# A change to a kernel

A Trainium2 kernel in raw Bass. Each change is traced through the code before it is run; then its result is given, and at the end why.

## The inputs

From the reference program:

~~~python
kernel_name = 'mk_gnn_ffn_d2_gnn_r8_d0b781'
~~~

The reference program's inputs, by name, type and shape:

~~~text
x: float32 [2500, 256]
src: int32 [80000]
dst: int32 [80000]
edge_type_8: int32 [80000]
L0_gnn_basis: float32 [4, 256, 256]
L0_gnn_comp: float32 [8, 4]
L0_gnn_loop_weight: float32 [256, 256]
L0_gnn_bias_param: float32 [256]
L0_ffn_attention_mask: float32 [8, 1, 1, 512]
L0_ffn_wr: float32 [256, 1]
L0_ffn_br: float32 [1]
L0_ffn_w1: float32 [256, 1024]
L0_ffn_b1: float32 [1024]
L0_ffn_w2: float32 [1024, 256]
L0_ffn_b2: float32 [256]
L1_gnn_g0: float32 [256]
L1_gnn_b0: float32 [256]
L1_gnn_W1a: float32 [256, 256]
L1_gnn_b1a: float32 [256]
L1_gnn_g1: float32 [256]
L1_gnn_bt1: float32 [256]
L1_gnn_W1b: float32 [256, 256]
L1_gnn_b1b: float32 [256]
L1_gnn_W2a: float32 [256, 256]
L1_gnn_b2a: float32 [256]
L1_gnn_g2: float32 [256]
L1_gnn_bt2: float32 [256]
L1_gnn_W2b: float32 [256, 256]
L1_gnn_b2b: float32 [256]
L1_ffn_sW1: float32 [256, 256]
L1_ffn_sb1: float32 [256]
L1_ffn_sW2: float32 [256, 128]
L1_ffn_sb2: float32 [128]
L1_ffn_sW3: float32 [128, 256]
L1_ffn_sb3: float32 [256]
L1_ffn_eW1: float32 [4, 256, 128]
L1_ffn_eb1: float32 [4, 128]
L1_ffn_eW2: float32 [4, 128, 64]
L1_ffn_eb2: float32 [4, 64]
L1_ffn_eW3: float32 [4, 64, 256]
L1_ffn_eb3: float32 [4, 256]
L1_ffn_gW: float32 [256, 4]
L1_ffn_gb: float32 [4]
~~~

## The kernel

This version passes the check below. Parts that the changes do not touch are left out, as marked.

~~~python
from contextlib import ExitStack
import concourse.bass as bass
from concourse import mybir
F32 = mybir.dt.float32
BF16 = mybir.dt.bfloat16
I32 = mybir.dt.int32
U16 = mybir.dt.uint16
ALU = mybir.AluOpType
ACT = mybir.ActivationFunctionType
AX = mybir.AxisListType.X
P = 128
N = 2500
D = 256
KD = D // P
E = 80000
TP = 125
NT = N // TP
TG = 4
G = NT // TG
GN = TP * TG
CH = E // P
CJ = CH // TP
U = 4
PAD = CH + 2 * U
R = 8
NB = 4
H = 1024
HM = H // P
KEEP = 1249
EPS = 1e-5
NE = 4
EH1, EH2 = 128, 64
FAR = 4096.0
PARTS = 3
EXACT = 254.0
AB = 5
TB = 8
BLOCKS = [(0, 8), (8, 16), (16, 20)]
class Count:
    def __init__(self, sem):
        self.sem, self.base, self.k, self.reg, self.per = sem, 0, 0, None, 0
    def step(self, ins):
        ins.then_inc(self.sem, 1)
        self.k += 1
        return self.at(self.k)
    def at(self, k):
        return self.base + k if self.reg is None else self.reg * self.per + (self.base + k)
    def enter(self, reg, per):
        self.base, self.k, self.reg, self.per = self.base + self.k, 0, reg, per
    def leave(self, trips):
        assert self.k == self.per, (self.k, self.per)
        self.base, self.k, self.reg = self.base + trips * self.per, 0, None
def gnn_ffn_kernel(nc, a, out, h_table, x_table):
    with ExitStack() as ctx:
        def sb(name, shape, dt=F32):
            return ctx.enter_context(nc.sbuf_tensor(name, shape, dt))
        def sem(name):
            return ctx.enter_context(nc.semaphore(name))
        bank = [ctx.enter_context(nc.psum_tensor(f"bank{i}", [P, 512], F32)) for i in range(8)]
        bank16 = [b[:, :].bitcast(BF16) for b in bank]
        class Area:
            def __init__(self, name, words):
                self.t, self.words, self.n = sb(name, [P, words]), words, 0
            def take(self, words, parts=P, dt=None):
                v = self.t[0:parts, self.n:self.n + words]
                self.n += words
                assert self.n <= self.words, (self.n, self.words)
                return v if dt is None else v.bitcast(dt)
            def anew(self, at=0):
                self.n = at
                return self
        NH = N // 2
        X = sb("X", [TP, NT, D])
        adj = Area("adj", NT * NH)
# ... lines 75 to 80 left out
        zeros = sb("zeros", [P, P], BF16)
        node_no = sb("node_no", [P, NT * P], U16)
# ... lines 83 to 87 left out
        earlier = sb("earlier", [TP, TG * NE * NE])
        src_of = sb("src_of", [P, PAD], I32)
        dst_of = sb("dst_of", [P, PAD])
        rng = sb("rng", [1, 2 * NT], I32)
        slot = sb("slot", [P, U], I32)
        stats = sb("stats", [TP, TG, 6])
        mv = sb("mv", [TP, TG, 2])
# ... lines 95 to 126 left out
        near = adj.take(CH, NT)
        chunk_no = adj.take(CH, NT)
        bias_row = adj.take(D, 1)
        nrm = low.anew(4100).take(TG * D, TP).rearrange("p (t d) -> p t d", t=TG)
        hot_src = rows.anew().take(U * NH, P, BF16).rearrange("p (u n) -> p u n", u=U)
        mid.anew()
        abf = mid.take(NH, TP, BF16)
        over_junk = mid.take(NH, TP, BF16)
        msg = mid.take(U * D).rearrange("p (u d) -> p u d", u=U)
        onehot = mid.take(U * P).rearrange("p (u n) -> p u n", u=U)
        hot16 = mid.take(U * P // 2, P, BF16).rearrange("p (u n) -> p u n", u=U)
        hrow_of = mid.take(PAD, P, I32)
        agg = low.anew().take(NT * D, TP).rearrange("p (t d) -> p t d", t=NT)
        AT = adj.anew().take(NT * NH, TP, BF16).rearrange("p (t n) -> p t n", t=NT)
        at_flat = adj.anew().take(NT * NH, TP, BF16)
        XT = rows.anew().take(KD * N).rearrange("p (k n) -> p k n", k=KD)
        mid.anew()
        WB = mid.take(N)
# ... lines 145 to 153 left out
        Y = rows.anew().take(NT * D, TP).rearrange("p (t d) -> p t d", t=NT)
        Ys = mid.anew().take(PARTS * NT * D // 2, TP, BF16).rearrange("p (s t d) -> p s t d", s=PARTS, t=NT)
        ZT = mid.anew().take(KD * N).rearrange("p (k n) -> p k n", k=KD)
# ... lines 157 to 186 left out
        consts = sem("consts")
# ... lines 188 to 190 left out
        spread_ok, spread_bc, lohi_ok, lohi_t, rng_ok = (sem(n) for n in (
            "spread_ok", "spread_bc", "lohi_ok", "lohi_t", "rng_ok"))
# ... lines 193 to 196 left out
        hst_dma = [sem(f"hst_dma{i}") for i in range(2)]
        used, hot, slot_ok = sem("used"), sem("hot"), sem("slot_ok")
        gathered = [sem(f"gathered{u}") for u in range(U)]
        tile_sum, tile_read, a_read, over_ok, at_t, at_ev, at_ok = (sem(n) for n in (
            "tile_sum", "tile_read", "a_read", "over_ok", "at_t", "at_ev", "at_ok"))
        split_a, split_d, u_mm, u_act, u_dve = (sem(n) for n in ("split_a", "split_d", "u_mm", "u_act", "u_dve"))
        over_max_ok, over_mm, flag_ok = sem("over_max_ok"), sem("over_mm"), sem("flag_ok")
        few_table, few_dma, few_slot, few_used, few_made, few_sum, few_read, few_t, few_ev, few_xt = (sem(n) for n in (
# ... lines 205 to 207 left out
        f1, f1e, f2, f2e = sem("f1"), sem("f1e"), sem("f2"), sem("f2e")
# ... lines 209 to 215 left out
        LN = {"stage0": 0, "stage1": 1, "stage2": 2, "stage3": 3}
        @block.sync
        def _(sp):
            def node_dma(dst, src, lo, hi, s):
                sp.dma_start(dst(0, lo), src(0, lo)).then_inc(s, 16)
                sp.dma_start(dst(lo, hi), src(lo, hi)).then_inc(s, 16)
# ... lines 222 to 243 left out
            sp.sem_inc(table_ok, 1)
            sp.wait_ge(at_ok, 1)
            sp.dma_start(w1, a["L0_ffn_w1"].rearrange("(k p) n -> p k n", p=P)).then_inc(ld_ffn, 16)
            sp.dma_start(w2, a["L0_ffn_w2"].rearrange("(k p) n -> p k n", p=P)).then_inc(ld_ffn, 16)
            sp.dma_start(b2_row, a["L0_ffn_b2"].unsqueeze(0)).then_inc(ld_ffn, 16)
            sp.wait_ge(f2e, 2 + NT)
            for i, name in enumerate(("L1_gnn_W1a", "L1_gnn_W1b", "L1_gnn_W2a", "L1_gnn_W2b")):
                sp.dma_start(gw[:, i, :, :], a[name].rearrange("(k p) n -> p k n", p=P)).then_inc(ld_gin, 16)
            for dst, name in ((b1b_row, "L1_gnn_b1b"), (b2b_row, "L1_gnn_b2b")):
                sp.dma_start(dst, a[name].unsqueeze(0)).then_inc(ld_gin, 16)
            sp.wait_ge(flag_ok, 1)
            inexact = sp.value_load(flag[0:1, 0:1], min_val=0, max_val=1)
# ... lines 256 to 282 left out
        def _(pool):
            pool.memset(ident[:, :], 0.0).then_inc(consts, 1)
            pool.memset(ones[:, :], 1.0).then_inc(consts, 1)
            pool.memset(zeros[:, :], 0.0).then_inc(consts, 1)
            pool.memset(m_exact[:, :], -EXACT).then_inc(consts, 1)
            pool.memset(half[:, :], -0.5).then_inc(consts, 1)
            pool.memset(tri[:, :], 1.0).then_inc(consts, 1)
            pool.memset(earlier[:, :], 1.0).then_inc(consts, 1)
            pool.memset(dst_of[:, CH:PAD], -1.0).then_inc(consts, 1)
            pool.memset(src_of[:, CH:PAD], 0).then_inc(consts, 1)
            pool.memset(hrow_of[:, CH:PAD], 0).then_inc(consts, 1)
            pool.iota(node_no[:, :], pattern=[[1, NT * P]], base=0, channel_multiplier=0,
                      allow_small_or_imprecise_dtypes=True).then_inc(consts, 1)
            pool.iota(chunk_no, pattern=[[1, CH]], base=0, channel_multiplier=0,
                      allow_small_or_imprecise_dtypes=True).then_inc(consts, 1)
            pool.iota(tile_lo[:, :], pattern=[[1, 1]], base=0, channel_multiplier=TP,
                      allow_small_or_imprecise_dtypes=True).then_inc(consts, 1)
            pool.iota(tile_hi[:, :], pattern=[[1, 1]], base=TP, channel_multiplier=TP,
                      allow_small_or_imprecise_dtypes=True).then_inc(consts, 1)
            pool.wait_ge(consts, 14)
            pool.affine_select(out=ident[:, :], in_=ident[:, :], compare_op=ALU.not_equal, fill=1.0,
                               base=0, pattern=[[-1, P]], channel_multiplier=1).then_inc(consts, 1)
            pool.affine_select(out=tri[:, :], in_=tri[:, :], compare_op=ALU.is_gt, fill=0.0,
                               base=0, pattern=[[-1, TP]], channel_multiplier=1).then_inc(consts, 1)
            pool.affine_select(out=earlier[:, :].rearrange("p (t e j) -> p t e j", t=TG, e=NE),
                               in_=earlier[:, :].rearrange("p (t e j) -> p t e j", t=TG, e=NE),
                               compare_op=ALU.is_gt, fill=0.0, base=0,
                               pattern=[[0, TG], [1, NE], [-1, NE]], channel_multiplier=0).then_inc(consts, 1)
            def col(dst, name, **kw):
                pool.dma_start(dst, a[name].rearrange("(m p) -> p m", **kw)).then_inc(ld_small, 16)
# ... lines 313 to 322 left out
            def ln_root(g, ln):
                pool.wait_ge(ln_var, g + (ln * G + 1))
                pool.tensor_tensor(rstd[:, :], veps[:, :], half[0:TP, 0:TG], ALU.pow).then_inc(ln_rstd, 1)
# ... lines 326 to 328 left out
            pool.reg_mov(sent, 0)
            pool.wait_ge(rng_ok, 1)
            with pool.Fori(0, NT) as t:
                first = pool.value_load(rng[0:1, bass.ds(t, 1)], min_val=0, max_val=CH - 1)
                end = pool.value_load(rng[0:1, bass.ds(t + NT, 1)], min_val=1, max_val=CH + U)
                with pool.Fori(first, end, U) as c:
                    n = pool.snap(sent, min_val=0, max_val=NT * PAD)
                    for u in range(U):
                        pool.wait_ge(slot_ok, n + (u + 1))
                        pool.sem_inc(pool_passed, 1)
                        pool.wait_ge(table_ok, 1)
                        pool.indirect_dma_start(msg[:, u, :], None, h_table,
                                                bass.IndirectOffsetOnAxis(slot[:, u:u + 1], 0)).then_inc(gathered[u], 16)
                    pool.reg_add(sent, sent, U)
            with pool.Fori(0, G) as g:
# ... lines 344 to 354 left out
            for times in range(3):
# ... lines 356 to 359 left out
                with pool.If(inexact > 0):
                    pool.wait_ge(few_table, 1 + times)
                    with pool.Fori(0, NT) as t:
                        first = pool.value_load(rng[0:1, bass.ds(t, 1)], min_val=0, max_val=CH - 1)
                        end = pool.value_load(rng[0:1, bass.ds(t + NT, 1)], min_val=1, max_val=CH + U)
                        with pool.Fori(first, end, U) as c:
                            n = pool.snap(sent, min_val=0, max_val=2 * NT * PAD)
                            for u in range(U):
                                pool.wait_ge(few_slot, n + (u + 1))
                                pool.sem_inc(pool_passed, 1)
                                pool.wait_ge(few_table, 1 + times)
                                pool.indirect_dma_start(few_msg[:, u, :], None, x_table,
                                                        bass.IndirectOffsetOnAxis(slot[:, u:u + 1], 0)).then_inc(few_landed[u], 16)
                            pool.reg_add(sent, sent, U)
            pool.wait_ge(ld_moe, 16 * 10)
# ... lines 375 to 379 left out
        def _(dve):
            order = Count(dve_order)
            def link(ins):
                dve.wait_ge(dve_order, order.step(ins))
# ... lines 384 to 387 left out
            nc.vector.scalar_tensor_tensor(out=edge_f[:, 1, :], in0=edge_f[:, 0, :], scalar=float(R),
                                           in1=edge_f[:, 1, :], op0=ALU.mult, op1=ALU.add).then_inc(edges_f, 1)
            targets = edge_f[:, 2, :].rearrange("p (j e) -> p j e", j=CJ)
            order.step(nc.vector.tensor_reduce(cmax[:, 0, :], targets, AX, ALU.max))
            link(nc.vector.tensor_reduce(cmax[:, 1, :], targets, AX, ALU.min))
            dve.wait_ge(consts, 17)
            order.step(nc.vector.tensor_copy(ident16[:, :], ident[:, :]))
            for i in range(2):
                nc.vector.tensor_tensor(
                    spread[:, i, :].rearrange("p (q j) -> p q j", j=CJ),
                    ident[0:TP, 0:TP].unsqueeze(2).to_broadcast([TP, TP, CJ]),
                    cmax[:, i, :].unsqueeze(1).to_broadcast([TP, TP, CJ]), ALU.mult).then_inc(spread_ok, 1)
            for i, dst in enumerate((src_of, hrow_of, dst_of)):
                dve.wait_ge(edges_t, i + 1)
                v = dst[:, 0:CH].rearrange("p (q j) -> p j q", j=CJ)
                nc.vector.tensor_copy(v[:, 0:4, :], bank[2 * i][:, 0:4 * TP].rearrange("p (j q) -> p j q", j=4)).then_inc(edges_ev, 1)
                nc.vector.tensor_copy(v[:, 4, :], bank[2 * i + 1][:, 0:TP]).then_inc(edges_ev, 1)
            for i, (limit, op, far, red) in enumerate(((tile_lo, ALU.is_lt, FAR, ALU.min), (tile_hi, ALU.is_ge, -FAR, ALU.max))):
# ... lines 406 to 414 left out
            nc.vector.scalar_tensor_tensor(out=lohi[:, 1:2], in0=lohi[:, 0:1], scalar=float(U + 1), in1=lohi[:, 1:2],
                                           op0=ALU.add, op1=ALU.max).then_inc(lohi_ok, 1)
            dve.wait_ge(lohi_t, 1)
            dve.wait_ge(edges_ev, 6)
            nc.vector.tensor_copy(rng[:, :], bank[2][0:1, 0:2 * NT]).then_inc(rng_ok, 1)
            dve.wait_ge(ld_w0, 64)
            for b in range(NB):
                for r in range(R):
# ... lines 423 to 426 left out
                    else:
                        dve.wait_ge(dve_order, order.at(order.k - R + 1))
                        order.step(nc.vector.scalar_tensor_tensor(out=w, in0=basis[:, b, :, :], scalar=c, in1=w,
                                                                  op0=ALU.mult, op1=ALU.add))
            dve.wait_ge(dve_order, order.at(order.k))
            dve.sem_inc(w0_ok, 1)
            def layernorm(g, ln):
                for j in range(TG):
                    s = order.step(nc.vector.bn_stats(stats[:, j, :], X[:, bass.ds(g * TG + j, 1), :].rearrange("p a d -> p (a d)")))
                dve.wait_ge(dve_order, s)
                dve.sem_inc(dve_passed, 1)
                for j in range(TG):
                    s = order.step(nc.vector.bn_aggr(mv[:, j, :], stats[:, j, :]))
                dve.wait_ge(dve_order, s)
                nc.vector.tensor_scalar(veps[:, :], mv[:, :, 1], EPS, None, ALU.add).then_inc(ln_var, 1)
                dve.wait_ge(ln_rstd, g + (ln * G + 1))
                dve.wait_ge(ln_t, g + (ln * G + 1))
                if ln == 3:
                    dve.wait_ge(ln_kept, 1 + 2 * G)
                elif ln:
                    dve.wait_ge(ln_kept, g + ((ln - 1) * G + 1))
                for j in range(TG):
                    nc.vector.tensor_scalar(nrm[:, j, :], X[:, bass.ds(g * TG + j, 1), :].rearrange("p a d -> p (a d)"),
                                            mv[:, j, 0:1], rstd[:, j:j + 1], ALU.subtract, ALU.mult).then_inc(ln_nrm, 1)
            dve.wait_ge(ld_x, 32)
            LN_STEPS = 2 * TG
            with dve.Fori(0, G) as g:
                order.enter(g, LN_STEPS)
                layernorm(g, 0)
                for j in range(TG):
# ... lines 457 to 461 left out
                    xt = X[:, bass.ds(g * TG + j, 1), :].rearrange("p a d -> p (a d)")
                    nc.vector.tensor_tensor(xt, xt, bank[6][0:TP, 0:D], ALU.add).then_inc(h_dve, 1)
            order.leave(G)
            made = dve.alloc_register("made")
            dve.reg_mov(made, 0)
            dve.wait_ge(rng_ok, 1)
            with dve.Fori(0, NT) as t:
                first = dve.value_load(rng[0:1, bass.ds(t, 1)], min_val=0, max_val=CH - 1)
                end = dve.value_load(rng[0:1, bass.ds(t + NT, 1)], min_val=1, max_val=CH + U)
                with dve.Fori(first, end, U) as c:
                    n = dve.snap(made, min_val=0, max_val=NT * PAD)
                    for u in range(U):
                        dve.wait_ge(used, n + (u + 1))
                        nc.vector.tensor_copy(slot[:, u:u + 1], hrow_of[:, bass.ds(c + u, 1)]).then_inc(slot_ok, 1)
                        targets = node_no[:, bass.ds(t * TP, P)]
                        nc.vector.tensor_scalar(hot16[:, u, :], targets, dst_of[:, bass.ds(c + u, 1)], None, ALU.is_equal).then_inc(hot, 1)
                        nc.vector.tensor_scalar(hot_src[:, u, :], node_no[:, 0:N], src_of[:, bass.ds(c + u, 1)], None, ALU.is_equal).then_inc(hot, 1)
                        nc.vector.tensor_scalar(onehot[:, u, :], targets, dst_of[:, bass.ds(c + u, 1)], None, ALU.is_equal).then_inc(hot, 1)
                    dve.reg_add(made, made, U)
            dve.wait_ge(h_dve, 3 + 3 * NT)
            dve.wait_ge(tile_read, 1 + NT)
            link(nc.vector.tensor_tensor(X[:, :, :], X[:, :, :], agg, ALU.add))
            dve.wait_ge(at_ev, 2 + len(BLOCKS) * NT)
            step = N + TP
            own = at_flat[:, 0:(NT - 1) * step].rearrange("p (t q) -> p t q", q=step)[:, :, 0:TP]
            last = at_flat[:, (NT - 1) * step:NT * N]
            nc.vector.tensor_tensor(own, own, ident16[0:TP, 0:TP].unsqueeze(1).to_broadcast([TP, NT - 1, TP]), ALU.add).then_inc(at_ok, 1)
            nc.vector.tensor_tensor(last, last, ident16[0:TP, 0:TP], ALU.add).then_inc(at_ok, 1)
            dve.wait_ge(over_ok, 1 + NT)
            nc.vector.tensor_reduce(over_max[:, :], over[:, :], AX, ALU.max).then_inc(over_max_ok, 1)
            dve.wait_ge(over_mm, 1)
# ... lines 493 to 511 left out
            for t in range(NT):
# ... lines 513 to 520 left out
                if t:
                    dve.wait_ge(dve_order, order.at(order.k - 2))
                s = order.step(nc.vector.scalar_tensor_tensor(out=rank_tri, in0=WB[0:TP, at:at + TP], scalar=w,
                                                              in1=tri[:, :], op0=ALU.is_equal, op1=ALU.mult,
# ... lines 525 to 529 left out
                                                op0=ALU.is_lt, op1=ALU.mult))
            with dve.Fori(0, G) as g:
                for j in range(TG):
                    dve.wait_ge(f2, g * TG + (j + 1))
                    xt = X[:, bass.ds(g * TG + j, 1), :].rearrange("p a d -> p (a d)")
                    nc.vector.scalar_tensor_tensor(out=xt, in0=bank[4 + j % 2][0:TP, 0:D],
                                                   scalar=gate_w[:, bass.ds(g * TG + j, 1)], in1=xt,
                                                   op0=ALU.mult, op1=ALU.add).then_inc(f2e, 1)
            dve.wait_ge(f2e, 2 + NT)
            with dve.Fori(0, G) as g:
                order.enter(g, LN_STEPS)
                layernorm(g, 2)
# ... lines 542 to 546 left out
            def bn_affine(i_gamma, i_beta, times):
                for k in range(KD):
                    s = order.step(nc.vector.bn_aggr(bn_mv[:, k, :], bn_st[:, k, :, :].rearrange("p g s -> p (g s)")))
                dve.wait_ge(dve_order, s)
                nc.vector.tensor_scalar(bn_ve[:, :], bn_mv[:, :, 1], EPS, None, ALU.add).then_inc(bn_ve_ok, 1)
                dve.wait_ge(bn_rs_ok, times)
                link(nc.vector.tensor_tensor(bn_sc[:, :], bn_rs[:, :], gin_col[:, i_gamma, :], ALU.mult))
                link(nc.vector.tensor_tensor(bn_ms[:, :], bn_mv[:, :, 0], bn_sc[:, :], ALU.mult))
                link(nc.vector.tensor_tensor(bn_bi[:, :], gin_col[:, i_beta, :], bn_ms[:, :], ALU.subtract))
# ... lines 556 to 564 left out
            for h, (lo, hi) in enumerate(((0, NT // 2), (NT // 2, NT))):
                link(nc.vector.tensor_tensor(Y[:, lo:hi, :], Y[:, lo:hi, :],
                                             bn_row[:, 0:D].unsqueeze(1).to_broadcast([TP, NT // 2, D]), ALU.mult))
                nc.vector.tensor_tensor(Y[:, lo:hi, :], Y[:, lo:hi, :],
                                        bn_row[:, D:2 * D].unsqueeze(1).to_broadcast([TP, NT // 2, D]), ALU.add).then_inc(y_ok, 1)
            dve.wait_ge(y_ok, 2)
            for layer in range(2):
                with dve.If(inexact > 0):
                    dve.wait_ge(at_ok, 2)
                    with dve.Fori(0, NT) as t:
                        first = dve.value_load(rng[0:1, bass.ds(t, 1)], min_val=0, max_val=CH - 1)
                        end = dve.value_load(rng[0:1, bass.ds(t + NT, 1)], min_val=1, max_val=CH + U)
                        with dve.Fori(first, end, U) as c:
                            n = dve.snap(made, min_val=0, max_val=2 * NT * PAD)
                            for u in range(U):
                                dve.wait_ge(few_used, n + (u + 1))
                                nc.vector.tensor_copy(slot[:, u:u + 1], src_of[:, bass.ds(c + u, 1)]).then_inc(few_slot, 1)
                                nc.vector.tensor_scalar(few_hot[:, u, :], node_no[:, bass.ds(t * TP, P)],
                                                        dst_of[:, bass.ds(c + u, 1)], None, ALU.is_equal).then_inc(few_made, 1)
                            dve.reg_add(made, made, U)
                        dve.wait_ge(few_sum, t + (layer * NT + 1))
                        dve.wait_ge(few_t, t + (layer * NT + 1))
                        yt = Y[:, bass.ds(t, 1), :].rearrange("p a d -> p (a d)")
                        nc.vector.tensor_tensor(few_tile, yt, bank[0][0:TP, 0:D], ALU.add).then_inc(few_read, 1)
                with dve.Else():
                    for h in range(2):
# ... lines 591 to 619 left out
            def v3(i):
                return small[:, i, :].rearrange("p (t e) -> p t e", t=TG)
            def over_e(col):
                return col.unsqueeze(2).to_broadcast([TP, TG, NE])
# ... lines 624 to 664 left out
        def _(act):
            def ln_copy(g, ln, dst):
                act.wait_ge(ln_t, g + (ln * G + 2))
                for k in range(KD):
                    nc.scalar.activation(dst(k), bank[k][:, 0:GN], ACT.Copy).then_inc(ln_ev, 1)
            with act.Fori(0, G) as g:
                ln_copy(g, 0, lambda k: pT0[:, k, :])
                for j in range(TG):
                    act.wait_ge(hst_free, g * TG + (j + 1))
                    for b in (0, 1):
                        act.wait_ge(h_mm, g * (5 * TG) + (5 * j + b + 1))
                        nc.scalar.activation(hst[:, j % 2, b * 512:(b + 1) * 512], bank[2 + b][0:TP, :], ACT.Copy).then_inc(h_act, 1)
            act.wait_ge(consts, 17)
            with act.Fori(0, NT) as t:
                act.wait_ge(tile_sum, t + 1)
                nc.scalar.activation(agg[:, bass.ds(t, 1), :].rearrange("p a d -> p (a d)"), bank[0][0:TP, 0:D], ACT.Copy).then_inc(tile_read, 1)
                act.wait_ge(at_t, t * len(BLOCKS) + 1)
                act.wait_ge(over_ok, t + 1)
                for i in range(AB):
                    nc.scalar.activation(abf[:, i * GN:(i + 1) * GN], bank[1 + i][0:TP, 0:GN], ACT.Copy).then_inc(a_read, 1)
                act.wait_ge(a_read, t * AB + 2 * AB)
                nc.scalar.activation(over_junk, abf, ACT.Relu, bias=m_exact[0:TP, :],
                                     accum_out=over[:, bass.ds(t, 1)]).then_inc(over_ok, 1)
                for b, (lo, hi) in enumerate(BLOCKS):
                    act.wait_ge(at_t, t * len(BLOCKS) + (b + 2))
                    nc.scalar.activation(AT[:, lo:hi, bass.ds(t * TP, TP)],
                                         bank16[6 + b % 2][0:TP, :].rearrange("p (s n) -> p s n", n=P)[:, 0:hi - lo, 0:TP],
                                         ACT.Copy).then_inc(at_ev, 1)
            act.wait_ge(ld_small, 16 * 15)
            with act.Fori(0, G) as g:
# ... lines 695 to 765 left out
        def _(pe):
# ... lines 767 to 774 left out
            pe.sem_inc(hst_free, 2)
            pe.sem_inc(tile_read, 1)
            pe.sem_inc(f1e, 4)
            pe.sem_inc(f2e, 2)
            pe.sem_inc(c1e, KD)
            pe.sem_inc(c2e, 2)
            pe.sem_inc(a_read, AB)
            pe.sem_inc(over_ok, 1)
            pe.sem_inc(at_t, 1)
            pe.sem_inc(at_ev, 2)
# ... lines 785 to 789 left out
            pe.sem_inc(wb_ok, 1)
            pe.wait_ge(consts, 17)
            pe.wait_ge(edges_f, 1)
            for i in range(3):
# ... lines 794 to 810 left out
            def ln_transposes(g, ln, ev_before):
                pe.wait_ge(ln_nrm, g * TG + (ln * NT + TG))
                if ev_before is not None:
                    pe.wait_ge(ln_ev, ev_before)
                for k in range(KD):
                    for j in range(TG):
                        last = nc.tensor.transpose(bank[k][:, j * TP:(j + 1) * TP], nrm[:, j, k * P:(k + 1) * P], ident[0:TP, 0:TP])
                last.then_inc(ln_t, 1)
# ... lines 819 to 836 left out
            pe.reg_mov(summed, 1)
            landed = pe.alloc_register("landed")
            pe.reg_mov(landed, 16)
            def chunks(t, start):
                n = pe.snap(summed, min_val=1, max_val=NT * PAD)
                l = pe.snap(landed, min_val=16, max_val=16 * NT * PAD)
                for u in range(U):
                    new = start and u == 0
                    pe.wait_ge(hot, (n - 1) * 3 + (3 * u + 2))
                    for i in range(AB):
                        if new:
                            pe.wait_ge(a_read, t * AB + (i + 1))
                        mm(bank[1 + i][:, 0:GN], hot16[:, u, :], hot_src[:, u, i * GN:(i + 1) * GN],
                           start=new, stop=True, skip_group_check=True)
                    if new:
                        pe.wait_ge(tile_read, t + 1)
                    pe.wait_ge(hot, (n - 1) * 3 + (3 * u + 3))
                    pe.wait_ge(gathered[u], l)
                    mm(bank[0][:, 0:D], onehot[:, u, :], msg[:, u, :], start=new, stop=True,
                       skip_group_check=True).then_inc(used, 1)
                pe.reg_add(summed, summed, U)
                pe.reg_add(landed, landed, 16)
            def transpose_rows(t):
                pe.wait_ge(a_read, t * AB + 2 * AB)
                for b, (lo, hi) in enumerate(BLOCKS):
                    pe.wait_ge(at_ev, t * len(BLOCKS) + (b + 1))
                    for s in range(lo, hi):
                        last = nc.tensor.transpose(bank16[6 + b % 2][0:TP, (s - lo) * P:(s - lo) * P + TP],
                                                   abf[:, s * TP:(s + 1) * TP], ident16[0:TP, 0:TP])
                    last.then_inc(at_t, 1)
            def tile(t, before):
                first = pe.value_load(rng[0:1, bass.ds(t, 1)], min_val=0, max_val=CH - 1)
                end = pe.value_load(rng[0:1, bass.ds(t + NT, 1)], min_val=1, max_val=CH + U)
                chunks(t, True)
                if before:
                    transpose_rows(t - 1)
                with pe.Fori(first + U, end, U):
                    chunks(t, False)
                mm(bank[0][:, 0:2], zeros[:, :], zeros[:, 0:2], start=False, stop=True, skip_group_check=True).then_inc(tile_sum, 1)
            pe.wait_ge(h_act, 2 + 2 * NT)
            pe.wait_ge(h_dve, 3 + 3 * NT)
# ... lines 878 to 881 left out
            pe.wait_ge(over_max_ok, 1)
            pe.wait_ge(at_ev, 2 + len(BLOCKS) * NT)
            mm(bank[7][0:1, 0:1], over_max[:, :], ones[0:TP, 0:1], start=True, stop=True).then_inc(over_mm, 1)
            pe.wait_ge(flag_ok, 1)
            inexact = pe.value_load(flag[0:1, 0:1], min_val=0, max_val=1)
# ... lines 887 to 899 left out
            with pe.Fori(0, G) as g:
# ... lines 901 to 905 left out
                    last.then_inc(f1, 1)
                pe.wait_ge(f1e, g * HM + (HM + 4))
                for j in range(TG):
                    pe.wait_ge(f2e, g * TG + (j + 1))
                    o = bank[4 + j % 2][0:TP, 0:D]
                    for m in range(HM):
                        mm(o, hT[:, m, j * TP:(j + 1) * TP], w2[:, m, :], start=(m == 0), stop=False)
                    mm(o, ones[0:1, 0:TP], b2_row, start=False, stop=True).then_inc(f2, 1)
            with pe.Fori(0, G) as g:
                ln_transposes(g, 2, g * KD + 2 * KD * G)
# ... lines 916 to 919 left out
            pe.wait_ge(ld_gin, 96)
            for layer in range(2):
                def few_round(new):
                    n = pe.snap(summed, min_val=1, max_val=2 * NT * PAD)
                    l = pe.snap(landed, min_val=16, max_val=2 * 16 * NT * PAD)
                    for u in range(U):
                        pe.wait_ge(few_made, n + u)
                        pe.wait_ge(few_landed[u], l)
                        mm(bank[0][:, 0:D], few_hot[:, u, :], few_msg[:, u, :], start=new and u == 0, stop=True,
                           skip_group_check=True).then_inc(few_used, 1)
                    pe.reg_add(summed, summed, U)
                    pe.reg_add(landed, landed, 16)
                with pe.If(inexact > 0):
                    pe.wait_ge(ln_ev, 3 * KD * G)
                    with pe.Fori(0, NT) as t:
                        first = pe.value_load(rng[0:1, bass.ds(t, 1)], min_val=0, max_val=CH - 1)
                        end = pe.value_load(rng[0:1, bass.ds(t + NT, 1)], min_val=1, max_val=CH + U)
                        pe.wait_ge(few_read, t + (layer * NT + 1))
                        few_round(True)
                        with pe.Fori(first + U, end, U):
                            few_round(False)
                        mm(bank[0][:, 0:2], zeros[:, :], zeros[:, 0:2], start=False, stop=True,
                           skip_group_check=True).then_inc(few_sum, 1)
                        pe.wait_ge(few_read, t + (layer * NT + 2))
                        pe.wait_ge(few_ev, t + (layer * NT + 1))
# ... lines 945 to 952 left out
                        def neighbours(s, start):
                            for part in range(PARTS):
                                for i in range(AB):
                                    if start and part == 0 and f == 1 and i >= 3:
                                        pe.wait_ge(u_act, layer * 6 + 1)
                                        pe.wait_ge(u_dve, layer * 4 + 1)
                                    w = Ys[:, part, bass.ds(s, 1), f * P:(f + 1) * P].rearrange("p a n -> p (a n)")
                                    v = AT[:, bass.ds(s, 1), i * GN:(i + 1) * GN].rearrange("p a n -> p (a n)")
                                    last = mm(bank[(5 * f + i) % 8][:, 0:GN], w, v, start=start and part == 0, stop=True,
                                              skip_group_check=True)
                            last.then_inc(u_mm, 1)
# ... lines 964 to 1020 left out
GATE_STEPS = 15
_INS = ["x", "src", "dst", "edge_type_8", "L0_gnn_basis", "L0_gnn_comp", "L0_gnn_loop_weight", "L0_gnn_bias_param",
# ... lines 1023 to 1027 left out
def kernel(**inputs):
# ... lines 1029 to 1034 left out
    for name in _INS:
        v = _np.ascontiguousarray(inputs[name])
        arrays[f"in_{name}"] = v
        args[name] = nc.dram_tensor(f"in_{name}", v.shape, _mybir.dt.from_np(v.dtype), kind="ExternalInput").ap()
    out = nc.dram_tensor("out_dram", (N, D), _mybir.dt.float32, kind="ExternalOutput").ap()
    h_table = nc.dram_tensor("h_table", (N * R, D), _mybir.dt.float32, kind="Internal").ap()
    x_table = nc.dram_tensor("x_table", (N, D), _mybir.dt.float32, kind="Internal").ap()
# ... lines 1042 to 1045 left out
~~~

## The check

Each version is built for the chip and then run in the instruction-level simulator with its race detector on. The run must end, and the outputs must be finite and agree with the reference within bounds. A version can fail by a data race, a semaphore race, a deadlock, NaN or inf, wrong values, a read of memory that it has not written, or a refusal by the build. The simulator fills memory that was never written with NaN and refuses most reads of bytes that still belong to an earlier tile. The race detector takes semaphore waits and drains, with what follows from them, as order. Queue order serves between TensorE's matmuls and transposes, except in the row-tile case below; on another engine it does not order a compute instruction's write after an earlier compute instruction's read, whatever the distance. It also counts as data races, when nothing orders them, two engines on one PSUM bank and 32-partition quadrant, reads included; two matmuls from different row tiles of one tiling mode into one bank and quadrant; and two Pool instructions in which different Q7 cores both read or both write the same 16 partitions, the cores being counted from each operand's start partition. A wait on an engine's compute instruction covers its earlier compute instructions. Most reads of SBUF or PSUM bytes last written under another tensor's name are refused, padding included.

## Change 1, to the kernel above

~~~diff
--- before.py
+++ after.py
@@ -21,7 +21,8 @@
 CH = E // P
 CJ = CH // TP
 U = 4
-PAD = CH + 2 * U
+PRE = U
+PAD = PRE + CH + 2 * U
 R = 8
 NB = 4
 H = 1024
@@ -33,6 +34,7 @@
 FAR = 4096.0
 PARTS = 3
 EXACT = 254.0
+AB_ACT, AB_DVE = (0, 2, 4), (1, 3)
 AB = 5
 TB = 8
 BLOCKS = [(0, 8), (8, 16), (16, 20)]
@@ -88,7 +90,7 @@
         earlier = sb("earlier", [TP, TG * NE * NE])
         src_of = sb("src_of", [P, PAD], I32)
         dst_of = sb("dst_of", [P, PAD])
-        rng = sb("rng", [1, 2 * NT], I32)
+        rng = sb("rng", [1, 3 * NT], I32)
         slot = sb("slot", [P, U], I32)
         stats = sb("stats", [TP, TG, 6])
         mv = sb("mv", [TP, TG, 2])
@@ -127,6 +129,7 @@
         near = adj.take(CH, NT)
         chunk_no = adj.take(CH, NT)
         bias_row = adj.take(D, 1)
+        lo_row = adj.take(2 * NT, 1)
         nrm = low.anew(4100).take(TG * D, TP).rearrange("p (t d) -> p t d", t=TG)
         hot_src = rows.anew().take(U * NH, P, BF16).rearrange("p (u n) -> p u n", u=U)
         mid.anew()
@@ -197,8 +200,8 @@
         hst_dma = [sem(f"hst_dma{i}") for i in range(2)]
         used, hot, slot_ok = sem("used"), sem("hot"), sem("slot_ok")
         gathered = [sem(f"gathered{u}") for u in range(U)]
-        tile_sum, tile_read, a_read, over_ok, at_t, at_ev, at_ok = (sem(n) for n in (
-            "tile_sum", "tile_read", "a_read", "over_ok", "at_t", "at_ev", "at_ok"))
+        tile_sum, tile_read, a_act, a_dve, over_ok, at_t, at_ev, at_ok = (sem(n) for n in (
+            "tile_sum", "tile_read", "a_act", "a_dve", "over_ok", "at_t", "at_ev", "at_ok"))
         split_a, split_d, u_mm, u_act, u_dve = (sem(n) for n in ("split_a", "split_d", "u_mm", "u_act", "u_dve"))
         over_max_ok, over_mm, flag_ok = sem("over_max_ok"), sem("over_mm"), sem("flag_ok")
         few_table, few_dma, few_slot, few_used, few_made, few_sum, few_read, few_t, few_ev, few_xt = (sem(n) for n in (
@@ -246,7 +249,7 @@
             sp.dma_start(w1, a["L0_ffn_w1"].rearrange("(k p) n -> p k n", p=P)).then_inc(ld_ffn, 16)
             sp.dma_start(w2, a["L0_ffn_w2"].rearrange("(k p) n -> p k n", p=P)).then_inc(ld_ffn, 16)
             sp.dma_start(b2_row, a["L0_ffn_b2"].unsqueeze(0)).then_inc(ld_ffn, 16)
-            sp.wait_ge(f2e, 2 + NT)
+            sp.wait_ge(f2e, 4 + NT)
             for i, name in enumerate(("L1_gnn_W1a", "L1_gnn_W1b", "L1_gnn_W2a", "L1_gnn_W2b")):
                 sp.dma_start(gw[:, i, :, :], a[name].rearrange("(k p) n -> p k n", p=P)).then_inc(ld_gin, 16)
             for dst, name in ((b1b_row, "L1_gnn_b1b"), (b2b_row, "L1_gnn_b2b")):
@@ -288,9 +291,9 @@
             pool.memset(half[:, :], -0.5).then_inc(consts, 1)
             pool.memset(tri[:, :], 1.0).then_inc(consts, 1)
             pool.memset(earlier[:, :], 1.0).then_inc(consts, 1)
-            pool.memset(dst_of[:, CH:PAD], -1.0).then_inc(consts, 1)
-            pool.memset(src_of[:, CH:PAD], 0).then_inc(consts, 1)
-            pool.memset(hrow_of[:, CH:PAD], 0).then_inc(consts, 1)
+            pool.memset(dst_of[:, :], -1.0).then_inc(consts, 1)
+            pool.memset(src_of[:, :], 0).then_inc(consts, 1)
+            pool.memset(hrow_of[:, :], 0).then_inc(consts, 1)
             pool.iota(node_no[:, :], pattern=[[1, NT * P]], base=0, channel_multiplier=0,
                       allow_small_or_imprecise_dtypes=True).then_inc(consts, 1)
             pool.iota(chunk_no, pattern=[[1, CH]], base=0, channel_multiplier=0,
@@ -329,8 +332,8 @@
             pool.reg_mov(sent, 0)
             pool.wait_ge(rng_ok, 1)
             with pool.Fori(0, NT) as t:
-                first = pool.value_load(rng[0:1, bass.ds(t, 1)], min_val=0, max_val=CH - 1)
-                end = pool.value_load(rng[0:1, bass.ds(t + NT, 1)], min_val=1, max_val=CH + U)
+                first = pool.value_load(rng[0:1, bass.ds(t, 1)], min_val=1, max_val=PRE + CH - 1)
+                end = pool.value_load(rng[0:1, bass.ds(t + NT, 1)], min_val=PRE + 1, max_val=PRE + CH + U)
                 with pool.Fori(first, end, U) as c:
                     n = pool.snap(sent, min_val=0, max_val=NT * PAD)
                     for u in range(U):
@@ -360,10 +363,10 @@
                 with pool.If(inexact > 0):
                     pool.wait_ge(few_table, 1 + times)
                     with pool.Fori(0, NT) as t:
-                        first = pool.value_load(rng[0:1, bass.ds(t, 1)], min_val=0, max_val=CH - 1)
-                        end = pool.value_load(rng[0:1, bass.ds(t + NT, 1)], min_val=1, max_val=CH + U)
+                        first = pool.value_load(rng[0:1, bass.ds(t, 1)], min_val=1, max_val=PRE + CH - 1)
+                        end = pool.value_load(rng[0:1, bass.ds(t + NT, 1)], min_val=PRE + 1, max_val=PRE + CH + U)
                         with pool.Fori(first, end, U) as c:
-                            n = pool.snap(sent, min_val=0, max_val=2 * NT * PAD)
+                            n = pool.snap(sent, min_val=0, max_val=4 * NT * PAD)
                             for u in range(U):
                                 pool.wait_ge(few_slot, n + (u + 1))
                                 pool.sem_inc(pool_passed, 1)
@@ -399,7 +402,7 @@
                     cmax[:, i, :].unsqueeze(1).to_broadcast([TP, TP, CJ]), ALU.mult).then_inc(spread_ok, 1)
             for i, dst in enumerate((src_of, hrow_of, dst_of)):
                 dve.wait_ge(edges_t, i + 1)
-                v = dst[:, 0:CH].rearrange("p (q j) -> p j q", j=CJ)
+                v = dst[:, PRE:PRE + CH].rearrange("p (q j) -> p j q", j=CJ)
                 nc.vector.tensor_copy(v[:, 0:4, :], bank[2 * i][:, 0:4 * TP].rearrange("p (j q) -> p j q", j=4)).then_inc(edges_ev, 1)
                 nc.vector.tensor_copy(v[:, 4, :], bank[2 * i + 1][:, 0:TP]).then_inc(edges_ev, 1)
             for i, (limit, op, far, red) in enumerate(((tile_lo, ALU.is_lt, FAR, ALU.min), (tile_hi, ALU.is_ge, -FAR, ALU.max))):
@@ -416,7 +419,13 @@
                                            op0=ALU.add, op1=ALU.max).then_inc(lohi_ok, 1)
             dve.wait_ge(lohi_t, 1)
             dve.wait_ge(edges_ev, 6)
-            nc.vector.tensor_copy(rng[:, :], bank[2][0:1, 0:2 * NT]).then_inc(rng_ok, 1)
+            link(nc.vector.tensor_copy(lo_row, bank[2][0:1, 0:2 * NT]))
+            firsts, ends, skips = (rng[:, i * NT:(i + 1) * NT] for i in range(3))
+            link(nc.vector.tensor_tensor(skips, lo_row[:, 0:NT], lo_row[:, NT:2 * NT], ALU.subtract))
+            link(nc.vector.tensor_scalar(skips, skips, U - 1, None, ALU.bitwise_and))
+            order.step(nc.vector.tensor_scalar(ends, lo_row[:, NT:2 * NT], float(PRE), None, ALU.add))
+            link(nc.vector.tensor_scalar(firsts, lo_row[:, 0:NT], float(PRE), None, ALU.add))
+            nc.vector.tensor_tensor(firsts, firsts, skips, ALU.subtract).then_inc(rng_ok, 1)
             dve.wait_ge(ld_w0, 64)
             for b in range(NB):
                 for r in range(R):
@@ -465,19 +474,35 @@
             made = dve.alloc_register("made")
             dve.reg_mov(made, 0)
             dve.wait_ge(rng_ok, 1)
-            with dve.Fori(0, NT) as t:
-                first = dve.value_load(rng[0:1, bass.ds(t, 1)], min_val=0, max_val=CH - 1)
-                end = dve.value_load(rng[0:1, bass.ds(t + NT, 1)], min_val=1, max_val=CH + U)
-                with dve.Fori(first, end, U) as c:
-                    n = dve.snap(made, min_val=0, max_val=NT * PAD)
-                    for u in range(U):
-                        dve.wait_ge(used, n + (u + 1))
-                        nc.vector.tensor_copy(slot[:, u:u + 1], hrow_of[:, bass.ds(c + u, 1)]).then_inc(slot_ok, 1)
-                        targets = node_no[:, bass.ds(t * TP, P)]
-                        nc.vector.tensor_scalar(hot16[:, u, :], targets, dst_of[:, bass.ds(c + u, 1)], None, ALU.is_equal).then_inc(hot, 1)
-                        nc.vector.tensor_scalar(hot_src[:, u, :], node_no[:, 0:N], src_of[:, bass.ds(c + u, 1)], None, ALU.is_equal).then_inc(hot, 1)
-                        nc.vector.tensor_scalar(onehot[:, u, :], targets, dst_of[:, bass.ds(c + u, 1)], None, ALU.is_equal).then_inc(hot, 1)
-                    dve.reg_add(made, made, U)
+            def hots(t, col, offset):
+                n = dve.snap(made, min_val=0, max_val=NT * PAD)
+                for u in range(U):
+                    c = col + (u + offset) % U
+                    dve.wait_ge(used, n + (u + 1))
+                    nc.vector.tensor_copy(slot[:, u:u + 1], hrow_of[:, bass.ds(c, 1)]).then_inc(slot_ok, 1)
+                    targets = node_no[:, bass.ds(t * TP, P)]
+                    nc.vector.tensor_scalar(hot16[:, u, :], targets, dst_of[:, bass.ds(c, 1)], None, ALU.is_equal).then_inc(hot, 1)
+                    nc.vector.tensor_scalar(hot_src[:, u, :], node_no[:, 0:N], src_of[:, bass.ds(c, 1)], None, ALU.is_equal).then_inc(hot, 1)
+                    nc.vector.tensor_scalar(onehot[:, u, :], targets, dst_of[:, bass.ds(c, 1)], None, ALU.is_equal).then_inc(hot, 1)
+                dve.reg_add(made, made, U)
+            def read_rows(t):
+                dve.wait_ge(tile_sum, t + 1)
+                dve.wait_ge(at_t, t * len(BLOCKS) + 1)
+                dve.wait_ge(over_ok, t + 1)
+                for i in AB_DVE:
+                    nc.vector.tensor_copy(abf[:, i * GN:(i + 1) * GN], bank[1 + i][0:TP, 0:GN]).then_inc(a_dve, 1)
+            def hot_tile(t, before):
+                first = dve.value_load(rng[0:1, bass.ds(t, 1)], min_val=1, max_val=PRE + CH - 1)
+                end = dve.value_load(rng[0:1, bass.ds(t + NT, 1)], min_val=PRE + 1, max_val=PRE + CH + U)
+                hots(t, first, U - 1)
+                if before:
+                    read_rows(t - 1)
+                with dve.Fori(first + U, end, U) as c:
+                    hots(t, c, 0)
+            hot_tile(0, False)
+            with dve.Fori(1, NT) as t:
+                hot_tile(t, True)
+            read_rows(NT - 1)
             dve.wait_ge(h_dve, 3 + 3 * NT)
             dve.wait_ge(tile_read, 1 + NT)
             link(nc.vector.tensor_tensor(X[:, :, :], X[:, :, :], agg, ALU.add))
@@ -530,12 +555,12 @@
                                                 op0=ALU.is_lt, op1=ALU.mult))
             with dve.Fori(0, G) as g:
                 for j in range(TG):
-                    dve.wait_ge(f2, g * TG + (j + 1))
+                    dve.wait_ge(f2, g * TG + (2 * (j // 2) + 2))
                     xt = X[:, bass.ds(g * TG + j, 1), :].rearrange("p a d -> p (a d)")
-                    nc.vector.scalar_tensor_tensor(out=xt, in0=bank[4 + j % 2][0:TP, 0:D],
+                    nc.vector.scalar_tensor_tensor(out=xt, in0=bank[4 + j // 2][0:TP, j % 2 * D:(j % 2 + 1) * D],
                                                    scalar=gate_w[:, bass.ds(g * TG + j, 1)], in1=xt,
                                                    op0=ALU.mult, op1=ALU.add).then_inc(f2e, 1)
-            dve.wait_ge(f2e, 2 + NT)
+            dve.wait_ge(f2e, 4 + NT)
             with dve.Fori(0, G) as g:
                 order.enter(g, LN_STEPS)
                 layernorm(g, 2)
@@ -572,10 +597,10 @@
                 with dve.If(inexact > 0):
                     dve.wait_ge(at_ok, 2)
                     with dve.Fori(0, NT) as t:
-                        first = dve.value_load(rng[0:1, bass.ds(t, 1)], min_val=0, max_val=CH - 1)
-                        end = dve.value_load(rng[0:1, bass.ds(t + NT, 1)], min_val=1, max_val=CH + U)
+                        first = dve.value_load(rng[0:1, bass.ds(t, 1)], min_val=1, max_val=PRE + CH - 1)
+                        end = dve.value_load(rng[0:1, bass.ds(t + NT, 1)], min_val=PRE + 1, max_val=PRE + CH + U)
                         with dve.Fori(first, end, U) as c:
-                            n = dve.snap(made, min_val=0, max_val=2 * NT * PAD)
+                            n = dve.snap(made, min_val=0, max_val=4 * NT * PAD)
                             for u in range(U):
                                 dve.wait_ge(few_used, n + (u + 1))
                                 nc.vector.tensor_copy(slot[:, u:u + 1], src_of[:, bass.ds(c + u, 1)]).then_inc(few_slot, 1)
@@ -677,12 +702,14 @@
             act.wait_ge(consts, 17)
             with act.Fori(0, NT) as t:
                 act.wait_ge(tile_sum, t + 1)
-                nc.scalar.activation(agg[:, bass.ds(t, 1), :].rearrange("p a d -> p (a d)"), bank[0][0:TP, 0:D], ACT.Copy).then_inc(tile_read, 1)
                 act.wait_ge(at_t, t * len(BLOCKS) + 1)
                 act.wait_ge(over_ok, t + 1)
-                for i in range(AB):
-                    nc.scalar.activation(abf[:, i * GN:(i + 1) * GN], bank[1 + i][0:TP, 0:GN], ACT.Copy).then_inc(a_read, 1)
-                act.wait_ge(a_read, t * AB + 2 * AB)
+                for i in AB_ACT:
+                    nc.scalar.activation(abf[:, i * GN:(i + 1) * GN], bank[1 + i][0:TP, 0:GN], ACT.Copy).then_inc(a_act, 1)
+                    if i == 0:
+                        nc.scalar.activation(agg[:, bass.ds(t, 1), :].rearrange("p a d -> p (a d)"), bank[0][0:TP, 0:D], ACT.Copy).then_inc(tile_read, 1)
+                act.wait_ge(a_act, t * 3 + 6)
+                act.wait_ge(a_dve, t * 2 + 4)
                 nc.scalar.activation(over_junk, abf, ACT.Relu, bias=m_exact[0:TP, :],
                                      accum_out=over[:, bass.ds(t, 1)]).then_inc(over_ok, 1)
                 for b, (lo, hi) in enumerate(BLOCKS):
@@ -775,10 +802,11 @@
             pe.sem_inc(hst_free, 2)
             pe.sem_inc(tile_read, 1)
             pe.sem_inc(f1e, 4)
-            pe.sem_inc(f2e, 2)
+            pe.sem_inc(f2e, 4)
             pe.sem_inc(c1e, KD)
             pe.sem_inc(c2e, 2)
-            pe.sem_inc(a_read, AB)
+            pe.sem_inc(a_act, 3)
+            pe.sem_inc(a_dve, 2)
             pe.sem_inc(over_ok, 1)
             pe.sem_inc(at_t, 1)
             pe.sem_inc(at_ev, 2)
@@ -837,27 +865,31 @@
             pe.reg_mov(summed, 1)
             landed = pe.alloc_register("landed")
             pe.reg_mov(landed, 16)
-            def chunks(t, start):
-                n = pe.snap(summed, min_val=1, max_val=NT * PAD)
-                l = pe.snap(landed, min_val=16, max_val=16 * NT * PAD)
-                for u in range(U):
-                    new = start and u == 0
-                    pe.wait_ge(hot, (n - 1) * 3 + (3 * u + 2))
-                    for i in range(AB):
-                        if new:
-                            pe.wait_ge(a_read, t * AB + (i + 1))
-                        mm(bank[1 + i][:, 0:GN], hot16[:, u, :], hot_src[:, u, i * GN:(i + 1) * GN],
-                           start=new, stop=True, skip_group_check=True)
+            def chunk(t, u, n, l, new=False):
+                pe.wait_ge(hot, (n - 1) * 3 + (3 * u + 2))
+                for i in range(AB):
                     if new:
-                        pe.wait_ge(tile_read, t + 1)
-                    pe.wait_ge(hot, (n - 1) * 3 + (3 * u + 3))
-                    pe.wait_ge(gathered[u], l)
-                    mm(bank[0][:, 0:D], onehot[:, u, :], msg[:, u, :], start=new, stop=True,
-                       skip_group_check=True).then_inc(used, 1)
+                        if i in AB_ACT:
+                            pe.wait_ge(a_act, t * 3 + (AB_ACT.index(i) + 1))
+                        else:
+                            pe.wait_ge(a_dve, t * 2 + (AB_DVE.index(i) + 1))
+                    mm(bank[1 + i][:, 0:GN], hot16[:, u, :], hot_src[:, u, i * GN:(i + 1) * GN],
+                       start=new, stop=True, skip_group_check=True)
+                if new:
+                    pe.wait_ge(tile_read, t + 1)
+                pe.wait_ge(hot, (n - 1) * 3 + (3 * u + 3))
+                pe.wait_ge(gathered[u], l)
+                mm(bank[0][:, 0:D], onehot[:, u, :], msg[:, u, :], start=new, stop=True,
+                   skip_group_check=True).then_inc(used, 1)
+            def counters():
+                return (pe.snap(summed, min_val=1, max_val=4 * NT * PAD),
+                        pe.snap(landed, min_val=16, max_val=4 * 16 * NT * PAD))
+            def count_round():
                 pe.reg_add(summed, summed, U)
                 pe.reg_add(landed, landed, 16)
             def transpose_rows(t):
-                pe.wait_ge(a_read, t * AB + 2 * AB)
+                pe.wait_ge(a_act, t * 3 + 6)
+                pe.wait_ge(a_dve, t * 2 + 4)
                 for b, (lo, hi) in enumerate(BLOCKS):
                     pe.wait_ge(at_ev, t * len(BLOCKS) + (b + 1))
                     for s in range(lo, hi):
@@ -865,13 +897,26 @@
                                                    abf[:, s * TP:(s + 1) * TP], ident16[0:TP, 0:TP])
                     last.then_inc(at_t, 1)
             def tile(t, before):
-                first = pe.value_load(rng[0:1, bass.ds(t, 1)], min_val=0, max_val=CH - 1)
-                end = pe.value_load(rng[0:1, bass.ds(t + NT, 1)], min_val=1, max_val=CH + U)
-                chunks(t, True)
+                first = pe.value_load(rng[0:1, bass.ds(t, 1)], min_val=1, max_val=PRE + CH - 1)
+                end = pe.value_load(rng[0:1, bass.ds(t + NT, 1)], min_val=PRE + 1, max_val=PRE + CH + U)
+                skip = pe.value_load(rng[0:1, bass.ds(t + 2 * NT, 1)], min_val=0, max_val=U - 1)
+                n, l = counters()
+                chunk(t, 0, n, l, new=True)
+                for u in range(1, U):
+                    with pe.If(skip < u):
+                        chunk(t, u, n, l)
+                    with pe.Else():
+                        pe.wait_ge(hot, (n - 1) * 3 + (3 * u + 3))
+                        pe.wait_ge(gathered[u], l)
+                        pe.sem_inc(used, 1)
+                count_round()
                 if before:
                     transpose_rows(t - 1)
                 with pe.Fori(first + U, end, U):
-                    chunks(t, False)
+                    n, l = counters()
+                    for u in range(U):
+                        chunk(t, u, n, l)
+                    count_round()
                 mm(bank[0][:, 0:2], zeros[:, :], zeros[:, 0:2], start=False, stop=True, skip_group_check=True).then_inc(tile_sum, 1)
             pe.wait_ge(h_act, 2 + 2 * NT)
             pe.wait_ge(h_dve, 3 + 3 * NT)
@@ -906,8 +951,8 @@
                     last.then_inc(f1, 1)
                 pe.wait_ge(f1e, g * HM + (HM + 4))
                 for j in range(TG):
-                    pe.wait_ge(f2e, g * TG + (j + 1))
-                    o = bank[4 + j % 2][0:TP, 0:D]
+                    pe.wait_ge(f2e, g * TG + (2 * (j // 2) + 2))
+                    o = bank[4 + j // 2][0:TP, j % 2 * D:(j % 2 + 1) * D]
                     for m in range(HM):
                         mm(o, hT[:, m, j * TP:(j + 1) * TP], w2[:, m, :], start=(m == 0), stop=False)
                     mm(o, ones[0:1, 0:TP], b2_row, start=False, stop=True).then_inc(f2, 1)
@@ -920,8 +965,8 @@
             pe.wait_ge(ld_gin, 96)
             for layer in range(2):
                 def few_round(new):
-                    n = pe.snap(summed, min_val=1, max_val=2 * NT * PAD)
-                    l = pe.snap(landed, min_val=16, max_val=2 * 16 * NT * PAD)
+                    n = pe.snap(summed, min_val=1, max_val=4 * NT * PAD)
+                    l = pe.snap(landed, min_val=16, max_val=4 * 16 * NT * PAD)
                     for u in range(U):
                         pe.wait_ge(few_made, n + u)
                         pe.wait_ge(few_landed[u], l)
@@ -932,8 +977,8 @@
                 with pe.If(inexact > 0):
                     pe.wait_ge(ln_ev, 3 * KD * G)
                     with pe.Fori(0, NT) as t:
-                        first = pe.value_load(rng[0:1, bass.ds(t, 1)], min_val=0, max_val=CH - 1)
-                        end = pe.value_load(rng[0:1, bass.ds(t + NT, 1)], min_val=1, max_val=CH + U)
+                        first = pe.value_load(rng[0:1, bass.ds(t, 1)], min_val=1, max_val=PRE + CH - 1)
+                        end = pe.value_load(rng[0:1, bass.ds(t + NT, 1)], min_val=PRE + 1, max_val=PRE + CH + U)
                         pe.wait_ge(few_read, t + (layer * NT + 1))
                         few_round(True)
                         with pe.Fori(first + U, end, U):
~~~

### Trace

1. Hunks in order.
 - `PRE = U`, `PAD = PRE + CH + 2 * U`: 4 and 637 columns, was 633.
 - `AB_ACT`, `AB_DVE`: split of the five adjacency slices over ScalarE and VectorE.
 - `rng` grows to `[1, 60]`; `lo_row` takes 40 words in `adj`.
 - `a_read` becomes `a_act` and `a_dve`.
 - `f2e` threshold goes 2+NT to 4+NT.
 - Memsets of `dst_of`, `src_of`, `hrow_of` now cover every column.
 - Loop bounds shift by PRE; edge copies go to `PRE:PRE + CH`.
 - VectorE computes firsts, ends and skips in `rng`.
 - `hots`, `read_rows`, `hot_tile` replace the VectorE edge loop.
 - `f2` outputs pair up, two halves in bank 4 and two in bank 5.
 - ScalarE reads slices 0, 2, 4 and bank 0; VectorE reads banks 2 and 4.
 - PE: `chunk`, `counters`, `count_round`, and an `If(skip < u)` whose Else does `pe.sem_inc(used, 1)`.

2. Does the alignment arithmetic hold? `lohi[:, 1:2]` is max(lo+5, hi), so end ≥ lo+5. Take lo=0, end=5: the difference is -5, and -5 & 3 = 3. Then first = 4+0-3 = 1, ends = 9, a span of 8, two rounds. With lo=624, end=629: skip 3, first 625, end 633; the last column read is 632, inside 637. With lo=10, end=50: -40 & 3 = 0, first 14, end 54, ten rounds. The declared bounds 1..628 and 5..633 fit.

3. Are the `rng` writes legal and ordered? `lo_row` is fp32, written from bank 2 and then read after `link`. The subtract writes int32; the AND has int32 in and out with integer immediate 3, which raw-bit mode takes unconverted. `ends` is stepped without a wait, but the next `link` waits on a later count that covers it. The last subtract carries `rng_ok`. `lo_row` lies in `adj` under the same tensor as `AT`, and the first `AT` write follows `tile_sum`, far behind `rng_ok`. Closed.

4. Full-width memsets against the copies: the VectorE copies come after `dve.wait_ge(consts, 17)`, and Pool reaches its last three increments only past `wait_ge(consts, 14)`. Still 14 plus 3 increments. `hrow_of` sits in `mid`, from word 4292 to 4929; whether an early `mid` view overlaps it is in left-out lines 95 to 126. No finding rests on that.

5. Does the rotated first round name the right columns? `hots(t, first, U - 1)` gives u=0 column first+3, and u=1,2,3 columns first+0,+1,+2. Columns before lo are offsets 0..skip-1, thus u=1..skip. PE runs `chunk` where `skip < u`, so exactly those are dropped. Column first+3 is always at or past lo because skip ≤ 3, so the `new=True` chunk is always real. Pool uses natural slots but only forwards `slot`, so the pairing holds.

6. Semaphores of the adjacency reads. `a_act` starts at 3, `a_dve` at 2. Tile 1, i=1 waits `a_dve` 3: 2 plus the first read of tile 0. Tile 1, i=4 waits `a_act` 6. Tile 19, i=3 waits 40 = 2 + 38. ScalarE in tile 0 waits 6 and 4, both slices complete. All agree.

7. Can the new VectorE wait deadlock? `read_rows(t-1)` follows the first `hots` of tile t, whose `used` waits are met by PE finishing tile t-1. It waits `tile_sum` t, issued at the end of tile t-1; `at_t` 3(t-1)+1, met by `transpose_rows(t-2)` inside tile t-1; `over_ok` t, met by initial 1 plus tiles 0..t-2. PE's new chunk of tile t waits the reads, which wait nothing later. The last `read_rows(NT - 1)` follows the loop. No cycle.

8. Bank conflicts there: VectorE reads banks 2 and 4 while ScalarE reads 1, 3, 5 and 0. PE's rewrite of each waits for that read's own count. Clean.

9. The `f2` pairing: `start=True` for j=1 clears bits of all of bank 4, but group j=0 has finished and its data stays. VectorE waits f2 g*4+2 for j=0,1, so PE has left bank 4. PE in g=1, j=0 waits f2e 6 = 4+2, both reads of bank 4 done. Closed.

10. The Else branch. `chunk(t, 0, ...)` issues five matmuls and a sixth, `.then_inc(used, 1)`, which increments on completion. With skip ≥ 1 the next PE instructions are `pe.wait_ge(hot, (n - 1) * 3 + (3 * u + 3))`, `pe.wait_ge(gathered[u], l)` and `pe.sem_inc(used, 1)`. Does any of these wait for the u=0 matmul? `hot` and `gathered[1]` are VectorE and DMA counts; VectorE makes all four slots before `read_rows`, so both can already be met. The Trainium skill's PSUM page says a semaphore operation runs on the sequencer, which waits only for dispatch of earlier instructions, so this increment is no completion signal.

11. Follow it on numbers. Let tile 0 have skip=3, n-1=0. With `used` taken to start at U (the line is among those left out; the first round's waits 1..4 before any PE work need it), it stands at 4. VectorE's second round waits `dve.wait_ge(used, n + (u + 1))` with n=4, so 5, before overwriting `slot`, `hot16`, `hot_src` and `onehot` of u=0. The 5 should mean the u=0 matmul finished. It can come instead from the Else increment of u=1, with 6 and 7 from u=2 and u=3, while the u=0 matmul still reads `hot16[:, 0, :]`. So two different increments can meet one wait, and behind it lies an overwrite of operands being read.

12. Does other printed code close this? Elsewhere a bare increment follows a completion wait: `dve.wait_ge(dve_order, order.at(order.k))` then `dve.sem_inc(w0_ok, 1)`. The Else has no wait on `used` itself. Queue order among TensorE instructions would help only if the checker counts the bare increment as one that covers earlier matmuls; that remains the one way out.

13. The skip is nonzero for most tiles, since (lo - end) & 3 is zero only by chance in one of four. Other counts and bounds hold. Ranking: the `used` increment that can overtake the u=0 completion comes first, as a semaphore race, with the data race on `hot16` and `onehot` as its consequence. The expected result is a refusal over `used`, with a substantial chance that the checker treats PE increments as in order and the version passes.

Verdict before the run: it fails with a semaphore race (chance of passing: 42 in 100).

### Result

The version failed with a semaphore race.

~~~text
SemaphoreRace: DVE (I-4630) waits for semaphore $135 used >= 5, which can be met by PE (I-3065) (incremented it to 5) and also by PE (I-3086) (incremented it to 6): on hardware the wait may pass after either.
~~~

## Trying a fix

Steps 10 and 11 found it: DVE's `used >= 5` should mean the u=0 matmul, PE (I-3065), which made it 5. PE (I-3086), which made it 6, is by that account the bare increment for u=1. The repair must put each skipped slot's increment on TensorE work.

~~~diff
--- before.py
+++ after.py
@@ -909,5 +909,5 @@
                         pe.wait_ge(hot, (n - 1) * 3 + (3 * u + 3))
                         pe.wait_ge(gathered[u], l)
-                        pe.sem_inc(used, 1)
+                        mm(bank[0][:, 0:2], zeros[:, :], zeros[:, 0:2], start=False, stop=True, skip_group_check=True).then_inc(used, 1)
                 count_round()
                 if before:
~~~

Every `used` increment after the initial value now comes from a TensorE matmul, so 6 follows 5 in completion order. The count per round stays U. The added matmul uses the operands that already close each tile, and adds zero to two columns of bank 0 after the u=0 chunk opened it; `tile_read` was waited there. The remaining risk is a second fault behind this one, in the new `If` branches or the shared reads. Chance of passing: 77 in 100.

The patched version passed the check.

The pass confirms that `used` raised by matmuls alone in `tile` leaves no refused wait; it does not test the rest of the change hunk by hunk, and the patched version was not run on a chip. The patch cures the fault. It gives up a skipped slot free of TensorE work: each now issues a two-column matmul of `zeros`. The printed `few_used` increments already ride on matmuls. The initial value of `used` stays on a left-out line. Putting the increment on TensorE work is not the only repair, as the "must" above suggests: a PE wait on `used` for the earlier increments, placed before the bare one, would order it as well (not run).

## Why change 1 failed

The rule that decides the case is the one that the Trainium skill's PSUM page gives and step 10 applies: an increment attached to an engine instruction fires on its completion, a bare one on the sequencer does not. Before the change every `used` increment in `chunks` sat on a matmul, and matmuls complete in program order, so a later count implied the earlier matmuls.

On a chip too, `hot16[:, 0, :]` or `onehot[:, 0, :]` could be rewritten while still read (not run).

The trace in hindsight. Steps 10 and 11 decided it, and step 12's open way out, that the checker might take PE increments as in order, is settled against it. Recounted: PAD 637, skip 3 for lo=0 and end=5, `a_dve` 40 and `a_act` 6 hold. Step 11's start of `used` at 4 rested on a left-out line; the counts in the message fit it. Step 4 left the overlap of `hrow_of` open on left-out lines; the patched version keeps that memset and passed. Step 13's share of one in four is an estimate.

To carry over. When a branch skips a TensorE matmul but must keep its semaphore count, check that the replacement increment rides on a later compute instruction of that engine, such as a matmul, or follows a wait for the earlier matmuls' completion or an explicit drain, since a bare sequencer increment can otherwise overtake matmuls still in flight.
